# First full version: graph-attention layer with residual and layer norm, edge windows of 128, hand-placed semaphores on five engines

A Trainium2 kernel in raw Bass, reviewed for correctness before it was run.

## The reference

~~~python
import numpy as np
import jax
import jax.numpy as jnp
def _softmax(x, axis=-1):
    return jax.nn.softmax(x, axis=axis)
def _gelu(x):
    return jax.nn.gelu(x, approximate=True)
def _silu(x):
    return jax.nn.silu(x)
def _sigmoid(x):
    return jax.nn.sigmoid(x)
def _layernorm(x, axis=-1, eps=1e-05):
    m = jnp.mean(x, axis=axis, keepdims=True)
    v = jnp.var(x, axis=axis, keepdims=True)
    return (x - m) / jnp.sqrt(v + eps)
def _scatter_add(tgt, idx, src, axis=0):
    return tgt.at[idx].add(src)
def _segment_sum(src, seg, n):
    return jax.ops.segment_sum(src, seg, n)
kernel_name = 'mk_gnn_resnorm_d1_gnn_r64_1eed80'
def setup_inputs(seed: int=0):
    np.random.seed(seed)
    _w = jnp.asarray
    def _rec_inputs():
        import jax
        import jax.numpy as jnp
        _gk = jax.random.key(seed)
        x = -0.0006008 + 1.001 * jax.random.normal(jax.random.fold_in(_gk, 1), (100000, 128), jnp.float32)
        src = jax.random.randint(jax.random.fold_in(_gk, 2), (50000,), 0, 100000, jnp.int32)
        dst = jax.random.randint(jax.random.fold_in(_gk, 3), (50000,), 0, 100000, jnp.int32)
        _o = jnp.argsort(dst, stable=True)
        src = src[_o]
        dst = dst[_o]
        edge_attr_64 = -0.000128692 + 0.999872 * jax.random.normal(jax.random.fold_in(_gk, 12), (50000, 64), jnp.float32)
        return (x, src, dst, edge_attr_64)
    x, src, dst, edge_attr_64 = _rec_inputs()
    def _L0_gnn_setup():
        import jax, jax.numpy as jnp
        import numpy as np
        N_NODES = 20000
        N_EDGES = 10000
        D_NODE = 128
        D_EDGE = 64
        D_OUT = 128
        key = jax.random.key(seed)
        ks = jax.random.split(key, 7)
        feats_node = jax.random.normal(ks[0], (N_NODES, D_NODE), dtype=jnp.float32)
        feats_edge = jax.random.normal(ks[1], (N_EDGES, D_EDGE), dtype=jnp.float32)
        Wn = 0.5 * jax.random.normal(ks[2], (D_OUT, D_NODE), dtype=jnp.float32)
        We = 0.5 * jax.random.normal(ks[3], (D_OUT, D_EDGE), dtype=jnp.float32)
        Wa = 0.5 * jax.random.normal(ks[4], (1, 3 * D_OUT), dtype=jnp.float32)
        src = jax.random.randint(ks[5], (N_EDGES,), 0, N_NODES, dtype=jnp.int32)
        dst = jax.random.randint(ks[6], (N_EDGES,), 0, N_NODES, dtype=jnp.int32)
        return {'feats_node': feats_node, 'feats_edge': feats_edge, 'Wn': Wn, 'We': We, 'Wa': Wa, 'src': src, 'dst': dst}
    _L0_gnn_all = _L0_gnn_setup()
    _L0_gnn_in = {k: v for k, v in _L0_gnn_all.items() if k in ('Wn', 'We', 'Wa')}
    del _L0_gnn_all
    return {'x': x, 'src': src, 'dst': dst, 'edge_attr_64': edge_attr_64, 'L0_gnn_Wn': _L0_gnn_in['Wn'], 'L0_gnn_We': _L0_gnn_in['We'], 'L0_gnn_Wa': _L0_gnn_in['Wa']}
def reference(x, src, dst, edge_attr_64, L0_gnn_Wn, L0_gnn_We, L0_gnn_Wa):
    import jax
    import jax.numpy as jnp
    def _L0_gnn_ref(feats_node, feats_edge, Wn, We, Wa, src, dst):
        import jax, jax.numpy as jnp
        import numpy as np
        N_NODES = 20000
        N_EDGES = 10000
        D_NODE = 128
        D_EDGE = 64
        D_OUT = 128
        n_nodes = feats_node.shape[0]
        d = Wn.shape[0]
        z_node = feats_node @ Wn.T
        z_edge = feats_edge @ We.T
        a_src, a_dst, a_e = (Wa[0, :d], Wa[0, d:2 * d], Wa[0, 2 * d:])
        z_src = z_node[src]
        z_dst = z_node[dst]
        logits = z_src @ a_src + z_dst @ a_dst + z_edge @ a_e
        e = jax.nn.leaky_relu(logits, negative_slope=0.2)
        m = jax.ops.segment_max(e, dst, num_segments=n_nodes)
        ex = jnp.exp(e - m[dst])
        s = jax.ops.segment_sum(ex, dst, num_segments=n_nodes)
        alpha = ex / jnp.where(s[dst] == 0, 1.0, s[dst])
        h = jax.ops.segment_sum(alpha[:, None] * z_src, dst, num_segments=n_nodes)
        return h
    x = _layernorm(x + _L0_gnn_ref(x, edge_attr_64, L0_gnn_Wn, L0_gnn_We, L0_gnn_Wa, src, dst), axis=-1)
    return x
_drawn_inputs = setup_inputs
def setup_inputs(seed=0):
    import zlib
    import numpy as np
    out = dict(_drawn_inputs(seed))
    spreads = {}
    factors = {}
    for name, (base, spread) in spreads.items():
        noise = np.random.default_rng([zlib.crc32(name.encode()), seed]).standard_normal(out[name].shape)
        drawn = base * np.exp(spread * noise) if base else spread * noise
        out[name] = jnp.asarray(drawn.astype(out[name].dtype))
    for name, factor in factors.items():
        out[name] = (out[name] * factor).astype(out[name].dtype)
    return out
~~~

## The kernel

A first version; none has passed the check yet.

The kernel uses the order of `dst` to give each 128-node tile one 128-edge window, found by a two-level search over `dst`. A first block builds the windows, their transposed columns and a `regular` flag. A second block streams groups of 32 tiles through three ring slots. For each tile it gathers source rows, scores the edges, takes a segment softmax with forward and reversed scans, and aggregates with a weighted one-hot matmul. It then projects, adds `x` in PSUM and normalises, with the next group's scoring interleaved into the current group's aggregation.

~~~python
import numpy as np
import concourse.bass as bass
from concourse import mybir
from contextlib import ExitStack
fp32 = mybir.dt.float32
i32 = mybir.dt.int32
ALU = mybir.AluOpType
ACT = mybir.ActivationFunctionType
AX = mybir.AxisListType
P = 128
STEP = 16
RUN = 200
K = 32
Q = 4
QG = K // Q
RING = 3
BIG = 1e38
EPS = 1e-5
SLOPE = 0.2
def gnn_layer(nc, x, src, dst, edge, Wn, We, Wa, out):
    N, D = x.shape
    E, DE = edge.shape
    NT = -(-N // P)
    LAST = N - (NT - 1) * P
    NB = -(-NT // P)
    GF = NT // K
    TT = NT - GF * K
    TQ = -(-TT // Q)
    LOOPS = (GF - 2) // RING
    WR = (E - P) // STEP + 1
    WR16 = WR // 16 * 16
    NR = E // RUN
    assert E % RUN == 0 and E % STEP == 0 and (E - P) % STEP == 0 and D == P and TT > 0
    EP = E // P
    CH = 39
    NCH = EP // CH
    ER = E - EP * P
    assert EP % CH == 0
    windows_src = nc.dram_tensor("windows_src", (WR, P), i32, kind="Internal").ap()
    windows_dst = nc.dram_tensor("windows_dst", (WR, P), i32, kind="Internal").ap()
    windows_edge = nc.dram_tensor("windows_edge", (WR, P), fp32, kind="Internal").ap()
    edge_score = nc.dram_tensor("edge_score", (E,), fp32, kind="Internal").ap()
    tile_rows = nc.dram_tensor("tile_rows", (NB * P, 2 * P + 2), fp32, kind="Internal").ap()
    def overlapped(a, rows, first=0):
        return bass.AP(tensor=a.tensor, offset=first * STEP, ap=[[STEP, rows], [1, P]])
    ctx = ExitStack()
    with ctx:
        def sb(name, shape, dt=fp32):
            return ctx.enter_context(nc.sbuf_tensor(name, shape, dt))
        def pb(name):
            return ctx.enter_context(nc.psum_tensor(name, [P, 512], fp32))
        def sem(name):
            return ctx.enter_context(nc.semaphore(name))
        ident = sb("ident", [P, P])
        ones = sb("ones", [P, P])
        node_iota_i = sb("node_iota_i", [P, P], i32)
        node_iota = sb("node_iota", [P, P])
        first_i = sb("first_i", [P, NB], i32)
        first = sb("first", [P, NB])
        pivots_i = sb("pivots_i", [1, NR], i32)
        pivots = sb("pivots", [1, NR])
        src_rows = sb("src_rows", [P, RING, K, D])
        scratch = src_rows[:, :, :, :].rearrange("p r k d -> p (r k d)")
        taken = [0]
        def carve(width, dt=fp32):
            at = taken[0]
            taken[0] += NB * width
            part = scratch[:, at:at + NB * width]
            return (part if dt == fp32 else part.bitcast(dt)).rearrange("p (b n) -> p b n", b=NB)
        runs = carve(RUN, i32)
        below = carve(max(NR, RUN))
        win_src = carve(P, i32)
        win_dst = carve(P, i32)
        src_f = carve(P)
        rel = carve(P)
        in_tile = carve(P)
        hit = carve(P)
        desc = carve(P)
        count = sb("count", [P, NB])
        run_f = sb("run_f", [P, NB])
        run_i = sb("run_i", [P, NB], i32)
        start_f = sb("start_f", [P, NB])
        start_i = sb("start_i", [P, NB], i32)
        start_r = sb("start_r", [P, NB], i32)
        start_k = sb("start_k", [P, NB], i32)
        win_edge = sb("win_edge", [P, NB, P])
        same = sb("same", [P, NB, P + 2])
        tally = sb("tally", [P, 2])
        verdict = sb("verdict", [1, 2])
        regular = sb("regular", [1, 1], i32)
        src_cols = sb("src_cols", [P, NB, P], i32)
        rel_cols = sb("rel_cols", [P, NB * P])
        wn = sb("wn", [P, D])
        we = sb("we", [P, DE])
        wa = sb("wa", [P, 3])
        wn_t = sb("wn_t", [D, P])
        v_src = sb("v_src", [P, D])
        v_dst = sb("v_dst", [D, P])
        v_edge = sb("v_edge", [P, DE])
        edge_in = sb("edge_in", [P, 2, CH, DE])
        edge_rest = sb("edge_rest", [P, DE])
        score = sb("score", [P, EP])
        score_rest = sb("score_rest", [P, 1])
        minus_half = sb("minus_half", [P, Q])
        x_ring = sb("x_ring", [P, RING, K, D])
        rows_ring = sb("rows_ring", [K, RING, 2 * P + 2])
        index_ring = sb("index_ring", [P, RING, K], i32)
        a_cols = sb("a_cols", [P, RING, K])
        b_cols = sb("b_cols", [P, RING, K])
        ab_cols = sb("ab_cols", [P, RING, K])
        w_cols = sb("w_cols", [P, RING, K])
        x_t = sb("x_t", [D, 2, Q * P])
        select = sb("select", [P, 2, Q * P])
        gather_t = sb("gather_t", [D, 2, Q * P])
        y_ring = sb("y_ring", [P, 4, Q * D])
        junk_a = sb("junk_a", [P, D])
        junk_b = sb("junk_b", [P, P])
        pen = sb("pen", [K, P + 1])
        zt = sb("zt", [K, P])
        z = sb("z", [K, P])
        m_run = sb("m_run", [K, P])
        m_seg = sb("m_seg", [K, P])
        z_sub = sb("z_sub", [K, P])
        ex = sb("ex", [K, P])
        s_run = sb("s_run", [K, P])
        s_seg = sb("s_seg", [K, P])
        s_inv = sb("s_inv", [K, P])
        alpha = sb("alpha", [K, P])
        bn6 = sb("bn6", [P, 2, Q, 6])
        mean_var = sb("mean_var", [P, 2, Q, 2])
        minus_mean = sb("minus_mean", [P, 2, Q])
        var_eps = sb("var_eps", [P, 2, Q])
        rstd = sb("rstd", [P, 2, Q])
        shift = sb("shift", [P, 2, Q])
        xt_bank = pb("xt_bank")
        b_bank = [pb(f"b_bank{i}") for i in range(2)]
        g_bank = [pb(f"g_bank{i}") for i in range(2)]
        y_bank = [pb(f"y_bank{i}") for i in range(2)]
        row_bank = pb("row_bank")
        pivots_in = sem("pivots_in")
        tables_out = sem("tables_out")
        iotas = sem("iotas")
        consts = sem("consts")
        dve = sem("dve")
        pivots_bc = sem("pivots_bc")
        run_ready = sem("run_ready")
        runs_in = sem("runs_in")
        start_ready = sem("start_ready")
        win_src_in = sem("win_src_in")
        win_dst_in = sem("win_dst_in")
        src_f_ready = sem("src_f_ready")
        rel_ready = sem("rel_ready")
        cols_ps = sem("cols_ps")
        cols_sb = sem("cols_sb")
        tally_ready = sem("tally_ready")
        tally_ps = sem("tally_ps")
        with nc.Block() as block:
            @block.sync
            def _(sp):
                sp.dma_start(pivots_i[:, :], dst.rearrange("(a b) -> b a", b=RUN)[0:1, :],
                             allow_slow_non_contiguous=True).then_inc(pivots_in, 16)
                for table, a in ((windows_dst, dst), (windows_src, src)):
                    sp.dma_start(table[0:WR16, :], overlapped(a, WR16)).then_inc(tables_out, 16)
                    sp.dma_start(table[WR16:WR, :], overlapped(a, WR - WR16, WR16)).then_inc(tables_out, 16)
                sp.wait_ge(tables_out, 64)
            @block.gpsimd
            def _(pool):
                nc.gpsimd.iota(first_i[:, :], pattern=[[P * P, NB]], base=0, channel_multiplier=P).then_inc(iotas, 1)
                nc.gpsimd.iota(node_iota_i[:, :], pattern=[[1, P]], base=0, channel_multiplier=0).then_inc(iotas, 1)
                nc.gpsimd.memset(ident[:, :], 0.0).then_inc(iotas, 1)
                nc.gpsimd.memset(minus_half[:, :], -0.5)
                pool.wait_ge(iotas, 3)
                nc.gpsimd.affine_select(out=ident[:, :], in_=ident[:, :], compare_op=ALU.not_equal, fill=1.0,
                                        base=0, pattern=[[-1, P]], channel_multiplier=1).then_inc(iotas, 1)
                pool.wait_ge(run_ready, 1)
                for b in range(NB):
                    pool.indirect_dma_start(
                        out=runs[:, b, :], out_offset=None, in_=dst.rearrange("(a b) -> a b", b=RUN),
                        in_offset=bass.IndirectOffsetOnAxis(ap=run_i[:, b:b + 1], axis=0)).then_inc(runs_in, 16)
                pool.wait_ge(start_ready, 1)
                pool.wait_ge(tables_out, 64)
                for table, win, arrived in ((windows_src, win_src, win_src_in), (windows_dst, win_dst, win_dst_in)):
                    for b in range(NB):
                        pool.indirect_dma_start(
                            out=win[:, b, :], out_offset=None, in_=table[:, :],
                            in_offset=bass.IndirectOffsetOnAxis(ap=start_k[:, b:b + 1], axis=0)).then_inc(arrived, 16)
            @block.tensor
            def _(pe):
                pe.wait_ge(consts, 1)
                nc.tensor.matmul(row_bank[:, 0:NR], ones[0:1, :], pivots[0:1, :], start=True, stop=True).then_inc(pivots_bc, 1)
                pe.wait_ge(iotas, 4)
                n = 0
                for ready, rows in ((src_f_ready, src_f), (rel_ready, rel)):
                    pe.wait_ge(ready, 1)
                    for b in range(NB):
                        if n >= 4:
                            pe.wait_ge(cols_sb, n - 3)
                        bank = (g_bank + y_bank)[n % 4]
                        nc.tensor.transpose(bank[:, 0:P], rows[:, b, :], ident[:, :]).then_inc(cols_ps, 1)
                        n += 1
                pe.wait_ge(tally_ready, 1)
                nc.tensor.matmul(row_bank[0:1, 0:2], ones[:, 0:1], tally[:, :], start=True, stop=True).then_inc(tally_ps, 1)
            @block.scalar
            def _(act):
                for n in range(2 * NB):
                    act.wait_ge(cols_ps, n + 1)
                    bank = (g_bank + y_bank)[n % 4]
                    to = src_cols[:, n, :] if n < NB else rel_cols[:, (n - NB) * P:(n - NB + 1) * P]
                    nc.scalar.activation(to, bank[:, 0:P], ACT.Copy).then_inc(cols_sb, 1)
            @block.vector
            def _(v):
                steps = [0]
                def chain(ins):
                    steps[0] += 1
                    ins.then_inc(dve, 1)
                    v.wait_ge(dve, steps[0])
                nc.vector.memset(ones[:, :], 1.0)
                v.wait_ge(pivots_in, 16)
                nc.vector.tensor_copy(pivots[:, :], pivots_i[:, :]).then_inc(consts, 1)
                v.wait_ge(iotas, 2)
                nc.vector.tensor_copy(node_iota[:, :], node_iota_i[:, :])
                chain(nc.vector.tensor_copy(first[:, :], first_i[:, :]))
                v.wait_ge(pivots_bc, 1)
                chain(nc.vector.tensor_tensor(
                    below[:, :, 0:NR], row_bank[:, 0:NR].rearrange("p (b n) -> p b n", b=1).to_broadcast([P, NB, NR]),
                    first[:, :].rearrange("p (b n) -> p b n", n=1).to_broadcast([P, NB, NR]), ALU.is_lt))
                chain(nc.vector.tensor_reduce(count[:, :], below[:, :, 0:NR], axis=AX.X, op=ALU.add))
                chain(nc.vector.tensor_scalar(run_f[:, :], count[:, :], -1.0, 0.0, ALU.add, ALU.max))
                nc.vector.tensor_copy(run_i[:, :], run_f[:, :]).then_inc(run_ready, 1)
                v.wait_ge(runs_in, 16 * NB)
                chain(nc.vector.tensor_tensor(
                    below[:, :, 0:RUN], runs[:, :, :],
                    first[:, :].rearrange("p (b n) -> p b n", n=1).to_broadcast([P, NB, RUN]), ALU.is_lt))
                chain(nc.vector.tensor_reduce(count[:, :], below[:, :, 0:RUN], axis=AX.X, op=ALU.add))
                chain(nc.vector.scalar_tensor_tensor(out=start_f[:, :], in0=run_f[:, :], scalar=float(RUN),
                                                     in1=count[:, :], op0=ALU.mult, op1=ALU.add))
                chain(nc.vector.tensor_copy(start_i[:, :], start_f[:, :]))
                shift_bits = STEP.bit_length() - 1
                chain(nc.vector.tensor_single_scalar(start_r[:, :], start_i[:, :], shift_bits, op=ALU.arith_shift_right))
                nc.vector.tensor_single_scalar(start_k[:, :], start_r[:, :], float(WR - 1), op=ALU.min).then_inc(start_ready, 1)
                v.wait_ge(win_src_in, 16 * NB)
                nc.vector.tensor_copy(src_f[:, :, :], win_src[:, :, :]).then_inc(src_f_ready, 1)
                v.wait_ge(win_dst_in, 16 * NB)
                nc.vector.tensor_tensor(
                    rel[:, :, :], win_dst[:, :, :],
                    first[:, :].rearrange("p (b n) -> p b n", n=1).to_broadcast([P, NB, P]), ALU.subtract).then_inc(rel_ready, 1)
                v.wait_ge(rel_ready, 1)
                nc.vector.memset(same[:, :, 0:P + 2], 0.0)
                chain(nc.vector.tensor_single_scalar(in_tile[:, :, :], rel[:, :, :], 0.0, op=ALU.is_ge))
                chain(nc.vector.tensor_tensor(same[:, :, 1:P], rel[:, :, 1:P], rel[:, :, 0:P - 1], ALU.is_equal))
                chain(nc.vector.tensor_tensor(desc[:, :, 1:P], rel[:, :, 1:P], rel[:, :, 0:P - 1], ALU.is_lt))
                chain(nc.vector.scalar_tensor_tensor(out=hit[:, :, :], in0=rel[:, :, :], scalar=float(P),
                                                     in1=in_tile[:, :, :], op0=ALU.is_lt, op1=ALU.mult))
                nc.vector.tensor_reduce(tally[:, 0:1], hit[:, :, :], axis=AX.XY, op=ALU.add)
                nc.vector.tensor_reduce(tally[:, 1:2], desc[:, :, 1:P], axis=AX.XY, op=ALU.add).then_inc(tally_ready, 1)
                v.wait_ge(tally_ps, 1)
                chain(nc.vector.tensor_copy(verdict[:, :], row_bank[0:1, 0:2]))
                chain(nc.vector.tensor_single_scalar(verdict[:, 1:2], verdict[:, 1:2], 0.0, op=ALU.is_equal))
                chain(nc.vector.scalar_tensor_tensor(out=regular[:, :], in0=verdict[:, 0:1], scalar=float(E),
                                                     in1=verdict[:, 1:2], op0=ALU.is_equal, op1=ALU.mult))
        weights_in = sem("weights_in")
        weights_ps = sem("weights_ps")
        weights_sb = sem("weights_sb")
        edge_arrived = [sem(f"edge_arrived{i}") for i in range(2)]
        edge_rest_in = sem("edge_rest_in")
        edge_used = sem("edge_used")
        edge_mul = sem("edge_mul")
        score_ready = sem("score_ready")
        score_out = sem("score_out")
        table_out = sem("table_out")
        same_out = sem("same_out")
        win_edge_in = sem("win_edge_in")
        x_in = [sem(f"x_in{i}") for i in range(RING)]
        x_zero = sem("x_zero")
        rows_in = [sem(f"rows_in{i}") for i in range(RING)]
        src_in = [[sem(f"src_in{i}_{q}") for q in range(QG)] for i in range(RING)]
        index_ready = sem("index_ready")
        xt_ps = sem("xt_ps")
        xt_sb = sem("xt_sb")
        b_ready = sem("b_ready")
        cols_done = sem("cols_done")
        sel_ready = sem("sel_ready")
        g_ps = sem("g_ps")
        g_sb = sem("g_sb")
        y_ps = sem("y_ps")
        stats_ready = sem("stats_ready")
        pow_done = sem("pow_done")
        rstd_ready = sem("rstd_ready")
        normed = sem("normed")
        stored = [sem(f"stored{i}") for i in range(4)]
        ab_ready = sem("ab_ready")
        ab_row = sem("ab_row")
        rowstep = sem("rowstep")
        ROWSTEPS = 8
        sub_ready = sem("sub_ready")
        ex_ready = sem("ex_ready")
        alpha_ready = sem("alpha_ready")
        alpha_col = sem("alpha_col")
        w_ready = sem("w_ready")
        bn_step = sem("bn_step")
        def quads(g):
            return [min(Q, TT - Q * s) for s in range(TQ)] if g is None else [Q] * QG
        class Group:
            def __init__(self, i, slot):
                self.i, self.slot = i, slot
                self.n = i * RING + slot
                self.tail = isinstance(i, int) and self.n == GF
                self.sizes = [min(Q, TT - Q * s) for s in range(TQ)] if self.tail else [Q] * QG
                self.tiles = sum(self.sizes)
            def exists(self):
                return not isinstance(self.i, int) or self.n <= GF
            def after(self, k):
                s = self.slot + k
                return Group(self.i + s // RING, s % RING)
        def over_groups(eng, body):
            with eng.Fori(0, LOOPS) as i:
                for slot in range(RING):
                    body(Group(i, slot))
            for n in range(LOOPS * RING, GF + 1):
                body(Group(n // RING, n % RING))
        def load_x(sp, g):
            rows = g.tiles if not g.tail else g.tiles - 1
            sp.dma_start(x_ring[:, g.slot, 0:rows, :],
                         x[bass.ds(g.n * (K * P), rows * P), :].rearrange("(k p) d -> p k d", p=P)).then_inc(x_in[g.slot], 16)
            if g.tail:
                sp.wait_ge(x_zero, 1)
                sp.dma_start(x_ring[0:LAST, g.slot, rows, :], x[N - LAST:N, :]).then_inc(x_in[g.slot], 16)
        def load_rows(sp, g):
            sp.dma_start(rows_ring[:, g.slot, :], tile_rows[bass.ds(g.n * K, K), :]).then_inc(rows_in[g.slot], 16)
        def x_count(g):
            return (g.i + 1) * 16 + (16 if g.tail else 0)
        def fast_sync(sp):
            sp.dma_start(wn[:, :], Wn[:, :]).then_inc(weights_in, 16)
            sp.dma_start(we[:, :], We[:, :]).then_inc(weights_in, 16)
            sp.dma_start(wa[:, :], Wa.rearrange("a (k d) -> d (a k)", k=3), allow_slow_non_contiguous=True).then_inc(weights_in, 16)
            edge_v = edge[0:EP * P, :].rearrange("(p t) d -> p t d", t=EP)
            for c in range(NCH):
                if c >= 2:
                    sp.wait_ge(edge_used, c - 1)
                sp.dma_start(edge_in[:, c % 2, :, :], edge_v[:, c * CH:(c + 1) * CH, :]).then_inc(edge_arrived[c % 2], 16)
                if c == 1:
                    sp.dma_start(edge_rest[0:ER, :], edge[EP * P:E, :]).then_inc(edge_rest_in, 16)
                    load_x(sp, Group(0, 0))
                    load_x(sp, Group(0, 1))
            sp.wait_ge(score_ready, 1)
            sp.dma_start(edge_score[0:EP * P].rearrange("(p t) -> p t", t=EP), score[:, :]).then_inc(score_out, 16)
            sp.dma_start(edge_score[EP * P:E].rearrange("(p t) -> p t", t=1), score_rest[0:ER, :]).then_inc(score_out, 16)
            tile_v = tile_rows.rearrange("(b p) c -> p b c", p=P)
            sp.dma_start(tile_v[:, :, 0:P + 2], same[:, :, :]).then_inc(same_out, 16)
            sp.wait_ge(score_out, 32)
            sp.dma_start(windows_edge[0:WR16, :], overlapped(edge_score, WR16)).then_inc(table_out, 16)
            sp.dma_start(windows_edge[WR16:WR, :], overlapped(edge_score, WR - WR16, WR16)).then_inc(table_out, 16)
            sp.wait_ge(win_edge_in, 16 * NB)
            sp.dma_start(tile_v[:, :, P + 2:2 * P + 2], win_edge[:, :, :]).then_inc(same_out, 16)
            sp.wait_ge(same_out, 32)
            load_rows(sp, Group(0, 0))
            load_rows(sp, Group(0, 1))
            def body(g):
                ahead = g.after(2)
                if ahead.exists():
                    sp.wait_ge(y_ps, QG * g.n)
                    sp.wait_ge(alpha_ready, g.n)
                    load_x(sp, ahead)
                    load_rows(sp, ahead)
                for s, tiles in enumerate(g.sizes):
                    sp.wait_ge(normed, QG * g.n + s + 1)
                    row = (g.n * K + s * Q) * P
                    whole = tiles - 1 if g.tail and s == TQ - 1 else tiles
                    sp.dma_start(out[bass.ds(row, whole * P), :].rearrange("(k p) d -> p k d", p=P),
                                 y_ring[:, s % 4, 0:whole * D].rearrange("p (k d) -> p k d", d=D)).then_inc(stored[s % 4], 16)
                    if whole < tiles:
                        sp.dma_start(out[N - LAST:N, :],
                                     y_ring[0:LAST, s % 4, whole * D:tiles * D]).then_inc(stored[s % 4], 16)
            over_groups(sp, body)
            uses = [0] * 4
            for n in range(GF + 1):
                for s in range(TQ if n == GF else QG):
                    uses[s % 4] += 16
            uses[(TQ - 1) % 4] += 16
            for k in range(4):
                sp.wait_ge(stored[k], uses[k])
        def fast_gpsimd(pool):
            def gather(g, s):
                if s == 0:
                    nc.gpsimd.tensor_copy(index_ring[:, g.slot, 0:g.tiles],
                                          src_cols[:, :, :].rearrange("p b q -> p (b q)")[:, bass.ds(g.n * K, g.tiles)]
                                          ).then_inc(index_ready, 1)
                    pool.wait_ge(index_ready, g.n + 1)
                for k in range(s * Q, s * Q + g.sizes[s]):
                    pool.indirect_dma_start(
                        out=src_rows[:, g.slot, k, :], out_offset=None, in_=x[:, :],
                        in_offset=bass.IndirectOffsetOnAxis(ap=index_ring[:, g.slot, k:k + 1], axis=0)
                    ).then_inc(src_in[g.slot][s], 16)
            tail = Group(GF // RING, GF % RING)
            for n in range(2):
                for s in range(QG):
                    gather(Group(0, n), s)
                if n == 0:
                    pool.wait_ge(table_out, 32)
                    for b in range(NB):
                        pool.indirect_dma_start(
                            out=win_edge[:, b, :], out_offset=None, in_=windows_edge[:, :],
                            in_offset=bass.IndirectOffsetOnAxis(ap=start_k[:, b:b + 1], axis=0)).then_inc(win_edge_in, 16)
            def body(g):
                ahead = g.after(2)
                if ahead.exists():
                    pool.wait_ge(g_ps, QG * g.n)
                    if ahead.tail:
                        pool.wait_ge(y_ps, QG * g.n)
                        nc.gpsimd.memset(x_ring[:, ahead.slot, ahead.tiles - 1, :], 0.0).then_inc(x_zero, 1)
                for s in range(max(len(g.sizes), len(ahead.sizes) if ahead.exists() else 0)):
                    if ahead.exists() and s < len(ahead.sizes):
                        gather(ahead, s)
                    if s < len(g.sizes):
                        n = QG * g.n + s
                        t = g.sizes[s]
                        pool.wait_ge(stats_ready, n + 1)
                        nc.gpsimd.tensor_tensor(rstd[:, s % 2, 0:t], var_eps[:, s % 2, 0:t],
                                                minus_half[:, 0:t], ALU.pow).then_inc(pow_done, 1)
                        pool.wait_ge(pow_done, n + 1)
                        nc.gpsimd.tensor_tensor(shift[:, s % 2, 0:t], minus_mean[:, s % 2, 0:t],
                                                rstd[:, s % 2, 0:t], ALU.mult).then_inc(rstd_ready, 1)
            over_groups(pool, body)
        def pe_transpose(pe, g, q):
            n = QG * g.n + q
            if q == 0:
                pe.wait_ge(x_in[g.slot], x_count(g))
            pe.wait_ge(xt_sb, n)
            for k in range(g.sizes[q]):
                last = nc.tensor.transpose(xt_bank[:, k * P:(k + 1) * P], x_ring[:, g.slot, q * Q + k, :], ident[:, :])
            last.then_inc(xt_ps, 1)
        def pe_b(pe, g, q):
            n = QG * g.n + q
            w = g.sizes[q] * P
            pe.wait_ge(xt_sb, n + 1)
            if isinstance(n, int):
                if n >= 2:
                    pe.wait_ge(cols_done, n - 1)
            else:
                pe.wait_ge(cols_done, n - 1)
            nc.tensor.matmul(b_bank[q % 2][:, 0:w], v_dst[:, :], x_t[:, q % 2, 0:w], start=True, stop=True).then_inc(b_ready, 1)
        def act_xt(act, g, q):
            n = QG * g.n + q
            w = g.sizes[q] * P
            act.wait_ge(xt_ps, n + 1)
            if not isinstance(n, int) or n >= 2:
                act.wait_ge(b_ready, n - 1)
            nc.scalar.activation(x_t[:, q % 2, 0:w], xt_bank[:, 0:w], ACT.Copy).then_inc(xt_sb, 1)
        def dve_cols(v, g, q):
            n = QG * g.n + q
            v.wait_ge(src_in[g.slot][q], (g.i + 1) * 64 if not g.tail else g.i * 64 + 16 * g.sizes[q])
            for k in range(q * Q, q * Q + g.sizes[q]):
                nc.vector.tensor_tensor_reduce(out=junk_a[:, :], in0=src_rows[:, g.slot, k, :], in1=v_src[:, :],
                                               scale=1.0, scalar=0.0, op0=ALU.mult, op1=ALU.add,
                                               accum_out=a_cols[:, g.slot, k:k + 1])
            v.wait_ge(b_ready, n + 1)
            for k in range(q * Q, q * Q + g.sizes[q]):
                j = k - q * Q
                last = nc.vector.scalar_tensor_tensor(
                    out=junk_b[:, :], in0=node_iota[:, :], scalar=rel_cols[:, bass.ds(g.n * K + k, 1)],
                    in1=b_bank[q % 2][:, j * P:(j + 1) * P], op0=ALU.is_equal, op1=ALU.mult,
                    accum_out=b_cols[:, g.slot, k:k + 1])
            last.then_inc(cols_done, 1)
        def dve_ab(v, g):
            v.wait_ge(cols_done, QG * g.n + len(g.sizes))
            t = g.tiles
            nc.vector.tensor_tensor(ab_cols[:, g.slot, 0:t], a_cols[:, g.slot, 0:t], b_cols[:, g.slot, 0:t],
                                    ALU.add).then_inc(ab_ready, 1)
        def pe_ab_rows(pe, g):
            pe.wait_ge(ab_ready, g.n + 1)
            nc.tensor.transpose(row_bank[0:g.tiles, 0:P], ab_cols[:, g.slot, 0:g.tiles], ident[:, :]).then_inc(ab_row, 1)
        def dve_rows_max(v, g):
            t = g.tiles
            base = ROWSTEPS * g.n
            kept = rows_ring[0:t, g.slot, 0:P + 1]
            v.wait_ge(rows_in[g.slot], (g.i + 1) * 16)
            nc.vector.tensor_scalar(pen[0:t, :], kept, -1.0, BIG, ALU.add, ALU.mult)
            v.wait_ge(ab_row, g.n + 1)
            nc.vector.tensor_tensor(zt[0:t, :], row_bank[0:t, 0:P], rows_ring[0:t, g.slot, P + 2:2 * P + 2],
                                    ALU.add).then_inc(rowstep, 1)
            v.wait_ge(rowstep, base + 1)
            nc.vector.scalar_tensor_tensor(out=z[0:t, :], in0=zt[0:t, :], scalar=SLOPE, in1=zt[0:t, :],
                                           op0=ALU.mult, op1=ALU.max).then_inc(rowstep, 1)
            v.wait_ge(rowstep, base + 2)
            nc.vector.tensor_tensor_scan(m_run[0:t, :], pen[0:t, 0:P], z[0:t, :], 0.0, ALU.add, ALU.max).then_inc(rowstep, 1)
            v.wait_ge(rowstep, base + 3)
            nc.vector.tensor_tensor_scan(m_seg[0:t, ::-1], pen[0:t, P:0:-1], m_run[0:t, ::-1], 0.0,
                                         ALU.add, ALU.max).then_inc(rowstep, 1)
            v.wait_ge(rowstep, base + 4)
            nc.vector.tensor_tensor(z_sub[0:t, :], z[0:t, :], m_seg[0:t, :], ALU.subtract).then_inc(sub_ready, 1)
        def act_exp(act, g):
            act.wait_ge(sub_ready, g.n + 1)
            nc.scalar.activation(ex[0:g.tiles, :], z_sub[0:g.tiles, :], ACT.Exp).then_inc(ex_ready, 1)
        def dve_rows_sum(v, g):
            t = g.tiles
            base = ROWSTEPS * g.n
            v.wait_ge(ex_ready, g.n + 1)
            nc.vector.tensor_tensor_scan(s_run[0:t, :], rows_ring[0:t, g.slot, 0:P], ex[0:t, :], 0.0,
                                         ALU.mult, ALU.add).then_inc(rowstep, 1)
            v.wait_ge(rowstep, base + 5)
            nc.vector.tensor_tensor_scan(s_seg[0:t, ::-1], rows_ring[0:t, g.slot, P:0:-1], s_run[0:t, ::-1], 0.0,
                                         ALU.mult, ALU.max).then_inc(rowstep, 1)
            v.wait_ge(rowstep, base + 6)
            nc.vector.scalar_tensor_tensor(out=s_run[0:t, :], in0=s_seg[0:t, :], scalar=0.0, in1=s_seg[0:t, :],
                                           op0=ALU.is_equal, op1=ALU.add).then_inc(rowstep, 1)
            v.wait_ge(rowstep, base + 7)
            nc.vector.reciprocal(s_inv[0:t, :], s_run[0:t, :]).then_inc(rowstep, 1)
            v.wait_ge(rowstep, base + 8)
            nc.vector.tensor_tensor(alpha[0:t, :], ex[0:t, :], s_inv[0:t, :], ALU.mult).then_inc(alpha_ready, 1)
        def pe_alpha_cols(pe, g):
            pe.wait_ge(alpha_ready, g.n + 1)
            t = g.tiles
            nc.tensor.transpose(row_bank[:, 256:256 + t], alpha[0:t, :], ident[0:t, 0:t]).then_inc(alpha_col, 1)
        def act_w(act, g):
            act.wait_ge(alpha_col, g.n + 1)
            nc.scalar.activation(w_cols[:, g.slot, 0:g.tiles], row_bank[:, 256:256 + g.tiles], ACT.Copy).then_inc(w_ready, 1)
        def dve_select(v, g, s):
            n = QG * g.n + s
            if s >= 2:
                v.wait_ge(g_ps, n - 1)
            else:
                v.wait_ge(g_ps, QG * g.n)
            for k in range(g.sizes[s]):
                col = s * Q + k
                last = nc.vector.tensor_scalar(
                    select[:, s % 2, k * P:(k + 1) * P], node_iota[:, :], rel_cols[:, bass.ds(g.n * K + col, 1)],
                    w_cols[:, g.slot, col:col + 1], ALU.is_equal, ALU.mult)
            last.then_inc(sel_ready, 1)
        def pe_gather(pe, g, s):
            n = QG * g.n + s
            pe.wait_ge(sel_ready, n + 1)
            pe.wait_ge(g_sb, QG * g.n + max(s - 1, 0))
            for k in range(g.sizes[s]):
                last = nc.tensor.matmul(g_bank[s % 2][:, k * P:(k + 1) * P], src_rows[:, g.slot, s * Q + k, :],
                                        select[:, s % 2, k * P:(k + 1) * P], start=True, stop=True)
            last.then_inc(g_ps, 1)
        def act_gather(act, g, s):
            n = QG * g.n + s
            w = g.sizes[s] * P
            act.wait_ge(g_ps, n + 1)
            act.wait_ge(y_ps, QG * g.n + max(s - 1, 0))
            nc.scalar.activation(gather_t[:, s % 2, 0:w], g_bank[s % 2][:, 0:w], ACT.Copy).then_inc(g_sb, 1)
        def pe_residual(pe, g, s):
            t = g.sizes[s]
            pe.wait_ge(normed, QG * g.n + max(s - 1, 0))
            nc.tensor.matmul(y_bank[s % 2][:, 0:t * D], ident[:, :],
                             x_ring[:, g.slot, s * Q:s * Q + t, :].rearrange("p k d -> p (k d)"), start=True, stop=False)
        def pe_project(pe, g, s):
            n = QG * g.n + s
            pe.wait_ge(g_sb, n + 1)
            t = g.sizes[s]
            for k in range(t):
                last = nc.tensor.matmul(y_bank[s % 2][:, k * D:(k + 1) * D], gather_t[:, s % 2, k * P:(k + 1) * P],
                                        wn_t[:, :], start=False, stop=(k == t - 1))
            last.then_inc(y_ps, 1)
        def dve_stats(v, g, s):
            n = QG * g.n + s
            t = g.sizes[s]
            v.wait_ge(y_ps, n + 1)
            for k in range(t):
                last = nc.vector.bn_stats(bn6[:, s % 2, k, :], y_bank[s % 2][:, k * D:(k + 1) * D])
            last.then_inc(bn_step, 1)
            v.wait_ge(bn_step, 2 * n + 1)
            for k in range(t):
                last = nc.vector.bn_aggr(mean_var[:, s % 2, k, :], bn6[:, s % 2, k, :])
            last.then_inc(bn_step, 1)
            v.wait_ge(bn_step, 2 * n + 2)
            nc.vector.tensor_scalar(minus_mean[:, s % 2, 0:t], mean_var[:, s % 2, 0:t, 0], -1.0, None, ALU.mult)
            nc.vector.tensor_scalar(var_eps[:, s % 2, 0:t], mean_var[:, s % 2, 0:t, 1], EPS, None, ALU.add).then_inc(stats_ready, 1)
        def act_norm(act, g, s):
            n = QG * g.n + s
            act.wait_ge(rstd_ready, n + 1)
            act.wait_ge(stored[s % 4], 16 * (QG // 4 * g.n + s // 4))
            for k in range(g.sizes[s]):
                last = nc.scalar.activation(y_ring[:, s % 4, k * D:(k + 1) * D], y_bank[s % 2][:, k * D:(k + 1) * D],
                                            ACT.Identity, scale=rstd[:, s % 2, k:k + 1], bias=shift[:, s % 2, k:k + 1])
            last.then_inc(normed, 1)
        def fast_tensor(pe):
            pe.wait_ge(weights_in, 48)
            nc.tensor.transpose(g_bank[0][:, 0:P], wn[:, :], ident[:, :]).then_inc(weights_ps, 1)
            nc.tensor.matmul(g_bank[1][:, 0:D], wa[:, 0:1].to_broadcast([P, P]), wn[:, :], start=True, stop=True).then_inc(weights_ps, 1)
            nc.tensor.matmul(y_bank[0][:, 0:P], wn[:, :], wa[:, 1:2].to_broadcast([P, P]), start=True, stop=True).then_inc(weights_ps, 1)
            nc.tensor.matmul(y_bank[1][:, 0:DE], wa[:, 2:3].to_broadcast([P, P]), we[:, :], start=True, stop=True).then_inc(weights_ps, 1)
            pe.wait_ge(weights_sb, 4)
            zero = Group(0, 0)
            for q in range(QG):
                pe_transpose(pe, zero, q)
                pe_b(pe, zero, q)
            pe_ab_rows(pe, zero)
            pe_alpha_cols(pe, zero)
            def body(g):
                nxt = g.after(1)
                nq = len(nxt.sizes) if nxt.exists() else 0
                for s in range(len(g.sizes)):
                    pe_gather(pe, g, s)
                    if 2 * s < nq:
                        pe_transpose(pe, nxt, 2 * s)
                    pe_residual(pe, g, s)
                    if 2 * s < nq:
                        pe_b(pe, nxt, 2 * s)
                    if 2 * s + 1 < nq:
                        pe_transpose(pe, nxt, 2 * s + 1)
                    pe_project(pe, g, s)
                    if 2 * s + 1 < nq:
                        pe_b(pe, nxt, 2 * s + 1)
                    if s == 4 and nq:
                        pe_ab_rows(pe, nxt)
                    if s == 6 and nq:
                        pe_alpha_cols(pe, nxt)
            over_groups(pe, body)
        def fast_scalar(act):
            for n, (to, bank, w) in enumerate(((wn_t, g_bank[0], P), (v_src, g_bank[1], D), (v_dst, y_bank[0], P), (v_edge, y_bank[1], DE))):
                act.wait_ge(weights_ps, n + 1)
                nc.scalar.activation(to[:, :], bank[:, 0:w], ACT.Copy).then_inc(weights_sb, 1)
            zero = Group(0, 0)
            for q in range(QG):
                act_xt(act, zero, q)
            act_exp(act, zero)
            act_w(act, zero)
            def body(g):
                nxt = g.after(1)
                nq = len(nxt.sizes) if nxt.exists() else 0
                for s in range(len(g.sizes)):
                    if 2 * s < nq:
                        act_xt(act, nxt, 2 * s)
                    act_gather(act, g, s)
                    if 2 * s + 1 < nq:
                        act_xt(act, nxt, 2 * s + 1)
                    if s:
                        act_norm(act, g, s - 1)
                    if s == 5 and nq:
                        act_exp(act, nxt)
                    if s == 7 and nq:
                        act_w(act, nxt)
                act_norm(act, g, len(g.sizes) - 1)
            over_groups(act, body)
        def fast_vector(v):
            v.wait_ge(weights_sb, 4)
            for c in range(NCH):
                v.wait_ge(edge_arrived[c % 2], 16 * (c // 2 + 1))
                nc.vector.tensor_tensor(
                    edge_in[:, c % 2, :, :], edge_in[:, c % 2, :, :],
                    v_edge[:, :].rearrange("p (t d) -> p t d", t=1).to_broadcast([P, CH, DE]), ALU.mult).then_inc(edge_mul, 1)
                v.wait_ge(edge_mul, c + 1)
                nc.vector.tensor_reduce(score[:, c * CH:(c + 1) * CH], edge_in[:, c % 2, :, :], axis=AX.X,
                                        op=ALU.add).then_inc(edge_used, 1)
            v.wait_ge(edge_rest_in, 16)
            nc.vector.tensor_tensor_reduce(out=junk_a[0:ER, 0:DE], in0=edge_rest[0:ER, :], in1=v_edge[0:ER, :],
                                           scale=1.0, scalar=0.0, op0=ALU.mult, op1=ALU.add,
                                           accum_out=score_rest[0:ER, :]).then_inc(score_ready, 1)
            zero = Group(0, 0)
            for q in range(QG):
                dve_cols(v, zero, q)
            dve_ab(v, zero)
            dve_rows_max(v, zero)
            dve_rows_sum(v, zero)
            def body(g):
                nxt = g.after(1)
                nq = len(nxt.sizes) if nxt.exists() else 0
                v.wait_ge(w_ready, g.n + 1)
                dve_select(v, g, 0)
                for s in range(len(g.sizes)):
                    for q in (2 * s, 2 * s + 1):
                        if q < nq:
                            dve_cols(v, nxt, q)
                    if s + 1 < len(g.sizes):
                        dve_select(v, g, s + 1)
                    if nq:
                        if s == 4:
                            dve_ab(v, nxt)
                        if s == 5:
                            dve_rows_max(v, nxt)
                        if s == 6:
                            dve_rows_sum(v, nxt)
                    dve_stats(v, g, s)
            over_groups(v, body)
        with nc.Block() as block:
            @block.sync
            def _(sp):
                ok = sp.value_load(regular[0:1, 0:1], min_val=0, max_val=1)
                with sp.If(ok):
                    fast_sync(sp)
            @block.gpsimd
            def _(pool):
                ok = pool.value_load(regular[0:1, 0:1], min_val=0, max_val=1)
                with pool.If(ok):
                    fast_gpsimd(pool)
            @block.tensor
            def _(pe):
                ok = pe.value_load(regular[0:1, 0:1], min_val=0, max_val=1)
                with pe.If(ok):
                    fast_tensor(pe)
            @block.scalar
            def _(act):
                ok = act.value_load(regular[0:1, 0:1], min_val=0, max_val=1)
                with act.If(ok):
                    fast_scalar(act)
            @block.vector
            def _(v):
                ok = v.value_load(regular[0:1, 0:1], min_val=0, max_val=1)
                with v.If(ok):
                    fast_vector(v)
_INS = ["x", "src", "dst", "edge_attr_64", "L0_gnn_Wn", "L0_gnn_We", "L0_gnn_Wa"]
def kernel(**inputs):
    import numpy as _np
    import concourse.bacc as _bacc
    from concourse import mybir as _mybir
    from concourse.bass_utils import run_bass_kernel_spmd as _run
    nc = _bacc.Bacc("TRN2", target_bir_lowering=False, num_devices=1)
    arrays, args = {}, []
    for name in _INS:
        a = _np.ascontiguousarray(inputs[name])
        arrays[f"in_{name}"] = a
        args.append(nc.dram_tensor(f"in_{name}", a.shape, _mybir.dt.from_np(a.dtype), kind="ExternalInput").ap())
    out = nc.dram_tensor("out_0", tuple(inputs["x"].shape), _mybir.dt.float32, kind="ExternalOutput").ap()
    gnn_layer(nc, *args, out)
    r = _run(nc, [arrays], core_ids=[0])
    return r.results[0]["out_0"]
~~~

## The check

The check is the build for the chip, then a run in the instruction-level simulator with its race detector on. The run must end, and the outputs must be finite and agree with the reference within bounds. The ways it can end:

A. it passes
B. a data race: two accesses to the same memory (SBUF, PSUM or DRAM) that nothing orders, a PSUM bank conflict among them
C. a semaphore race: a wait that different increments can meet, or an increment or clear that is not ordered with a wait and can change what the wait sees
D. deadlock or hang: instructions wait on each other for ever, whether the build finds the cycle, the simulator stops, or the run times out
E. NaN or inf turns up in an output or on the way
F. wrong values: finite, but they differ from the reference by more than the check allows
G. a read of memory that was never written or still holds another tile's data, or an access out of bounds
H. the build refuses the kernel: no space, an operand or instruction that the hardware rules do not allow, or a check of the builder such as low-precision accumulation
I. the chip stops the program with an error

## The review, before the run

**Sizes.** NT=782, LAST=32, NB=7, GF=24, TT=14 (quads 4,4,4,2), LOOPS=7. The loop covers groups 0–20, and 21–24 are unrolled. SBUF stays well under 208 KiB: `src_rows` and `x_ring` take 48 KiB each and `edge_in` about 20 KiB. The carved scratch uses 7·1346=9422 of 12288 words. PSUM is exactly eight banks. About 87 semaphores are used.

**Window search.** `run_f*200+count` is the first edge of the tile. It is rounded down to a multiple of 16 and clamped to 3117, whose window ends at edge 49999. A tile may hold 113 edges against a mean of 64, so `regular` should be 1. Padding tiles clamp to the last window and get no hits. Every gather index is in range.

**Block 1 ordering.** Dependent Vector steps go through `chain`. The 14 transposes rotate four banks with `pe.wait_ge(cols_sb, n - 3)`. `tables_out` is awaited at its full total of 64 and each gather set at 112. Scratch aliases `src_rows`, but its last uses precede the block boundary.

**Rings.**
- `x_ring` and `rows_ring`: loading g+2 overwrites slot g−1. `sp.wait_ge(y_ps, QG * g.n)` and `sp.wait_ge(alpha_ready, g.n)` cover the last readers.
- `src_rows` and `index_ring`: `pool.wait_ge(g_ps, QG * g.n)` covers the PE reads. It also covers the Vector reads and the old gathers, through `src_in`, `cols_done`, `alpha_ready` and `sel_ready`.
- `src_in` counts 64 per use. The tail expects 8·64+16·size, which matches its gathers.
- Tail `x_in[0]`: nine loads plus one extra make 160, equal to `x_count`. The extra load waits for `x_zero`.
- `y_ring`: `act.wait_ge(stored[s % 4], 16 * (QG // 4 * g.n + s // 4))` leaves one store in flight per slot. The final counts are 784 and 800, and both are awaited.

**PSUM.** `xt_bank` waits for `xt_sb`, `b_bank` for `cols_done` n−1, `g_bank` for `g_sb`, and `y_bank` for `normed`. Since `normed` follows the Pool's `rstd` work, it also protects the two-deep `bn6`, `var_eps`, `rstd` and `shift`. `row_bank` alternates owners through `ab_ready`, `ab_row`, `alpha_ready`, `alpha_col` and `w_ready`. The residual starts the whole bank and the projections add with `start=False`. The Trainium skill's PSUM page says a first matmul clears written bits over its bank, and no other matmul enters that bank in between. Several `start=True` outputs in `xt_bank` or `g_bank` are safe because none accumulates.

**Deadlock.** Steps s=0 to 7 were walked on all engines. The next group's quads finish by s=3. Its `dve_ab` and `pe_ab_rows` fall at s=4, max and exp at s=5, sum and alpha transpose at s=6, and `act_w` at s=7. Each wait has its producer earlier in the interleaving. In the prologue, `table_out` depends only on the edge phase, so the Pool's wait there ends. Group 23 into the tail (nq=4) also closes.

**Same-engine hazards.** Vector read-after-write is guarded by `dve`, `rel_ready`, `edge_mul`, `rowstep`, `bn_step` and `cols_done`. Only `junk_a` and `junk_b` are rewritten without a wait. Nothing reads them, and the VectorE queue is strict FIFO.

**Numerics.** `pen` is 0 or −1e38, so neither scan overflows. Column 128 of `same` is 0, which starts the reversed scan cleanly. exp gets arguments ≤ 0 and the sums are at least 1 for real segments. Padded rows have variance 0 plus eps. The weight folding, one-hot lookup and projection match the reference. All 100000 rows are stored.

**Least trusted.** Operand forms that only the builder can confirm: `ALU.pow` as a GpSimd `tensor_tensor`, register-held pointer scalars such as `rel_cols[:, bass.ds(g.n * K + k, 1)]`, and the reversed views `m_seg[0:t, ::-1]` and `pen[0:t, P:0:-1]`. After these comes `accum_out` on `scalar_tensor_tensor`, which must sum although `op1` is a multiply. No line of code closes these points, but no stated rule forbids them.

Chances: A 0.53, B 0.10, C 0.03, D 0.05, E 0.03, F 0.06, G 0.04, H 0.14, I 0.02.

Forecast: A

## The result

The version failed with a data race.

~~~text
RaceCondition: Single-core race (core 0)
WRITE(junk_a) without proper synchronization with prior op WRITE(junk_a) which is DVE instruction #47, but this WRITE is only synchronized with DVE instructions through #45.
Prior Instruction I-3816 : DVE TENSOR_TENSOR_REDUCE wait:S[edge_rest_in]>=16 out=[dt.float32@junk_a_set:[[128, 80], [1, 64]], dt.float32@score_rest_set:[[1, 80], [1, 1]]] in=[dt.float32@edge_rest_set:[[64, 80], [1, 64]], dt.float32@v_edge_set:[[64, 80], [1, 64]], 0, 1] isa_opcode=174 verify=True op_name=TENSOR_TENSOR_REDUCE rd1_en=True subdim=0 shape=CustomDveShape.TTSS imm2=0.0 row=1 perf_max=0 stateful=False 
Current Instruction I-3818 : DVE TENSOR_TENSOR_REDUCE wait:S[src_in0_0]>=64 out=[dt.float32@junk_a_set:[[128, 128], [1, 128]], dt.float32@a_cols_set:[[96, 128], [1, 1]]] in=[dt.float32@src_rows_set:[[12288, 128], [1, 128]], dt.float32@v_src_set:[[128, 128], [1, 128]], 0, 1] isa_opcode=174 verify=True op_name=TENSOR_TENSOR_REDUCE rd1_en=True subdim=0 shape=CustomDveShape.TTSS imm2=0.0 row=1 perf_max=0 stateful=False 
~~~

## The repair

A later version passed the same check. Against the failing version:

~~~diff
--- before.py
+++ after.py
@@ -105,6 +105,7 @@
         x_ring = sb("x_ring", [P, RING, K, D])
         rows_ring = sb("rows_ring", [K, RING, 2 * P + 2])
         index_ring = sb("index_ring", [P, RING, K], i32)
+        rel_ring = sb("rel_ring", [P, RING, K])
         a_cols = sb("a_cols", [P, RING, K])
         b_cols = sb("b_cols", [P, RING, K])
         ab_cols = sb("ab_cols", [P, RING, K])
@@ -113,8 +114,8 @@
         select = sb("select", [P, 2, Q * P])
         gather_t = sb("gather_t", [D, 2, Q * P])
         y_ring = sb("y_ring", [P, 4, Q * D])
-        junk_a = sb("junk_a", [P, D])
-        junk_b = sb("junk_b", [P, P])
+        junk_a = sb("junk_a", [P, 4, Q, D], mybir.dt.bfloat16)
+        junk_b = sb("junk_b", [P, 4, Q, P], mybir.dt.bfloat16)
         pen = sb("pen", [K, P + 1])
         zt = sb("zt", [K, P])
         z = sb("z", [K, P])
@@ -275,6 +276,7 @@
         rows_in = [sem(f"rows_in{i}") for i in range(RING)]
         src_in = [[sem(f"src_in{i}_{q}") for q in range(QG)] for i in range(RING)]
         index_ready = sem("index_ready")
+        rel_copied = sem("rel_copied")
         xt_ps = sem("xt_ps")
         xt_sb = sem("xt_sb")
         b_ready = sem("b_ready")
@@ -298,8 +300,9 @@
         alpha_col = sem("alpha_col")
         w_ready = sem("w_ready")
         bn_step = sem("bn_step")
-        def quads(g):
-            return [min(Q, TT - Q * s) for s in range(TQ)] if g is None else [Q] * QG
+        def at_least(eng, sem, value):
+            if not isinstance(value, int) or value > 0:
+                eng.wait_ge(sem, value)
         class Group:
             def __init__(self, i, slot):
                 self.i, self.slot = i, slot
@@ -313,7 +316,9 @@
                 s = self.slot + k
                 return Group(self.i + s // RING, s % RING)
         def over_groups(eng, body):
-            with eng.Fori(0, LOOPS) as i:
+            for n in range(RING):
+                body(Group(0, n))
+            with eng.Fori(1, LOOPS) as i:
                 for slot in range(RING):
                     body(Group(i, slot))
             for n in range(LOOPS * RING, GF + 1):
@@ -358,12 +363,12 @@
             def body(g):
                 ahead = g.after(2)
                 if ahead.exists():
-                    sp.wait_ge(y_ps, QG * g.n)
-                    sp.wait_ge(alpha_ready, g.n)
+                    at_least(sp, y_ps, QG * g.n)
+                    at_least(sp, alpha_ready, g.n)
                     load_x(sp, ahead)
                     load_rows(sp, ahead)
                 for s, tiles in enumerate(g.sizes):
-                    sp.wait_ge(normed, QG * g.n + s + 1)
+                    at_least(sp, normed, QG * g.n + s + 1)
                     row = (g.n * K + s * Q) * P
                     whole = tiles - 1 if g.tail and s == TQ - 1 else tiles
                     sp.dma_start(out[bass.ds(row, whole * P), :].rearrange("(k p) d -> p k d", p=P),
@@ -404,9 +409,9 @@
             def body(g):
                 ahead = g.after(2)
                 if ahead.exists():
-                    pool.wait_ge(g_ps, QG * g.n)
+                    at_least(pool, g_ps, QG * g.n)
                     if ahead.tail:
-                        pool.wait_ge(y_ps, QG * g.n)
+                        at_least(pool, y_ps, QG * g.n)
                         nc.gpsimd.memset(x_ring[:, ahead.slot, ahead.tiles - 1, :], 0.0).then_inc(x_zero, 1)
                 for s in range(max(len(g.sizes), len(ahead.sizes) if ahead.exists() else 0)):
                     if ahead.exists() and s < len(ahead.sizes):
@@ -425,44 +430,43 @@
             n = QG * g.n + q
             if q == 0:
                 pe.wait_ge(x_in[g.slot], x_count(g))
-            pe.wait_ge(xt_sb, n)
+            at_least(pe, xt_sb, n)
             for k in range(g.sizes[q]):
                 last = nc.tensor.transpose(xt_bank[:, k * P:(k + 1) * P], x_ring[:, g.slot, q * Q + k, :], ident[:, :])
             last.then_inc(xt_ps, 1)
         def pe_b(pe, g, q):
             n = QG * g.n + q
             w = g.sizes[q] * P
-            pe.wait_ge(xt_sb, n + 1)
-            if isinstance(n, int):
-                if n >= 2:
-                    pe.wait_ge(cols_done, n - 1)
-            else:
-                pe.wait_ge(cols_done, n - 1)
+            at_least(pe, xt_sb, n + 1)
+            at_least(pe, cols_done, n - 1)
             nc.tensor.matmul(b_bank[q % 2][:, 0:w], v_dst[:, :], x_t[:, q % 2, 0:w], start=True, stop=True).then_inc(b_ready, 1)
         def act_xt(act, g, q):
             n = QG * g.n + q
             w = g.sizes[q] * P
             act.wait_ge(xt_ps, n + 1)
-            if not isinstance(n, int) or n >= 2:
-                act.wait_ge(b_ready, n - 1)
+            at_least(act, b_ready, n - 1)
             nc.scalar.activation(x_t[:, q % 2, 0:w], xt_bank[:, 0:w], ACT.Copy).then_inc(xt_sb, 1)
         def dve_cols(v, g, q):
             n = QG * g.n + q
+            if q == 0:
+                nc.vector.tensor_copy(rel_ring[:, g.slot, 0:g.tiles],
+                                      rel_cols[:, bass.ds(g.n * K, g.tiles)]).then_inc(rel_copied, 1)
+                v.wait_ge(rel_copied, g.n + 1)
             v.wait_ge(src_in[g.slot][q], (g.i + 1) * 64 if not g.tail else g.i * 64 + 16 * g.sizes[q])
             for k in range(q * Q, q * Q + g.sizes[q]):
-                nc.vector.tensor_tensor_reduce(out=junk_a[:, :], in0=src_rows[:, g.slot, k, :], in1=v_src[:, :],
+                nc.vector.tensor_tensor_reduce(out=junk_a[:, q % 4, k % Q, :], in0=src_rows[:, g.slot, k, :], in1=v_src[:, :],
                                                scale=1.0, scalar=0.0, op0=ALU.mult, op1=ALU.add,
                                                accum_out=a_cols[:, g.slot, k:k + 1])
-            v.wait_ge(b_ready, n + 1)
+            at_least(v, b_ready, n + 1)
             for k in range(q * Q, q * Q + g.sizes[q]):
                 j = k - q * Q
                 last = nc.vector.scalar_tensor_tensor(
-                    out=junk_b[:, :], in0=node_iota[:, :], scalar=rel_cols[:, bass.ds(g.n * K + k, 1)],
+                    out=junk_b[:, q % 4, k % Q, :], in0=node_iota[:, :], scalar=rel_ring[:, g.slot, k:k + 1],
                     in1=b_bank[q % 2][:, j * P:(j + 1) * P], op0=ALU.is_equal, op1=ALU.mult,
                     accum_out=b_cols[:, g.slot, k:k + 1])
             last.then_inc(cols_done, 1)
         def dve_ab(v, g):
-            v.wait_ge(cols_done, QG * g.n + len(g.sizes))
+            at_least(v, cols_done, QG * g.n + len(g.sizes))
             t = g.tiles
             nc.vector.tensor_tensor(ab_cols[:, g.slot, 0:t], a_cols[:, g.slot, 0:t], b_cols[:, g.slot, 0:t],
                                     ALU.add).then_inc(ab_ready, 1)
@@ -508,7 +512,7 @@
             v.wait_ge(rowstep, base + 8)
             nc.vector.tensor_tensor(alpha[0:t, :], ex[0:t, :], s_inv[0:t, :], ALU.mult).then_inc(alpha_ready, 1)
         def pe_alpha_cols(pe, g):
-            pe.wait_ge(alpha_ready, g.n + 1)
+            at_least(pe, alpha_ready, g.n + 1)
             t = g.tiles
             nc.tensor.transpose(row_bank[:, 256:256 + t], alpha[0:t, :], ident[0:t, 0:t]).then_inc(alpha_col, 1)
         def act_w(act, g):
@@ -516,20 +520,17 @@
             nc.scalar.activation(w_cols[:, g.slot, 0:g.tiles], row_bank[:, 256:256 + g.tiles], ACT.Copy).then_inc(w_ready, 1)
         def dve_select(v, g, s):
             n = QG * g.n + s
-            if s >= 2:
-                v.wait_ge(g_ps, n - 1)
-            else:
-                v.wait_ge(g_ps, QG * g.n)
+            at_least(v, g_ps, n - 1)
             for k in range(g.sizes[s]):
                 col = s * Q + k
                 last = nc.vector.tensor_scalar(
-                    select[:, s % 2, k * P:(k + 1) * P], node_iota[:, :], rel_cols[:, bass.ds(g.n * K + col, 1)],
+                    select[:, s % 2, k * P:(k + 1) * P], node_iota[:, :], rel_ring[:, g.slot, col:col + 1],
                     w_cols[:, g.slot, col:col + 1], ALU.is_equal, ALU.mult)
             last.then_inc(sel_ready, 1)
         def pe_gather(pe, g, s):
             n = QG * g.n + s
             pe.wait_ge(sel_ready, n + 1)
-            pe.wait_ge(g_sb, QG * g.n + max(s - 1, 0))
+            at_least(pe, g_sb, n - 1)
             for k in range(g.sizes[s]):
                 last = nc.tensor.matmul(g_bank[s % 2][:, k * P:(k + 1) * P], src_rows[:, g.slot, s * Q + k, :],
                                         select[:, s % 2, k * P:(k + 1) * P], start=True, stop=True)
@@ -537,17 +538,18 @@
         def act_gather(act, g, s):
             n = QG * g.n + s
             w = g.sizes[s] * P
-            act.wait_ge(g_ps, n + 1)
-            act.wait_ge(y_ps, QG * g.n + max(s - 1, 0))
+            at_least(act, g_ps, n + 1)
+            at_least(act, y_ps, n - 1)
             nc.scalar.activation(gather_t[:, s % 2, 0:w], g_bank[s % 2][:, 0:w], ACT.Copy).then_inc(g_sb, 1)
         def pe_residual(pe, g, s):
             t = g.sizes[s]
-            pe.wait_ge(normed, QG * g.n + max(s - 1, 0))
+            n = QG * g.n + s
+            at_least(pe, normed, n - 1)
             nc.tensor.matmul(y_bank[s % 2][:, 0:t * D], ident[:, :],
                              x_ring[:, g.slot, s * Q:s * Q + t, :].rearrange("p k d -> p (k d)"), start=True, stop=False)
         def pe_project(pe, g, s):
             n = QG * g.n + s
-            pe.wait_ge(g_sb, n + 1)
+            at_least(pe, g_sb, n + 1)
             t = g.sizes[s]
             for k in range(t):
                 last = nc.tensor.matmul(y_bank[s % 2][:, k * D:(k + 1) * D], gather_t[:, s % 2, k * P:(k + 1) * P],
@@ -556,7 +558,7 @@
         def dve_stats(v, g, s):
             n = QG * g.n + s
             t = g.sizes[s]
-            v.wait_ge(y_ps, n + 1)
+            at_least(v, y_ps, n + 1)
             for k in range(t):
                 last = nc.vector.bn_stats(bn6[:, s % 2, k, :], y_bank[s % 2][:, k * D:(k + 1) * D])
             last.then_inc(bn_step, 1)
@@ -570,7 +572,7 @@
         def act_norm(act, g, s):
             n = QG * g.n + s
             act.wait_ge(rstd_ready, n + 1)
-            act.wait_ge(stored[s % 4], 16 * (QG // 4 * g.n + s // 4))
+            at_least(act, stored[s % 4], 16 * (QG // 4 * g.n + s // 4))
             for k in range(g.sizes[s]):
                 last = nc.scalar.activation(y_ring[:, s % 4, k * D:(k + 1) * D], y_bank[s % 2][:, k * D:(k + 1) * D],
                                             ACT.Identity, scale=rstd[:, s % 2, k:k + 1], bias=shift[:, s % 2, k:k + 1])
@@ -645,7 +647,7 @@
                 nc.vector.tensor_reduce(score[:, c * CH:(c + 1) * CH], edge_in[:, c % 2, :, :], axis=AX.X,
                                         op=ALU.add).then_inc(edge_used, 1)
             v.wait_ge(edge_rest_in, 16)
-            nc.vector.tensor_tensor_reduce(out=junk_a[0:ER, 0:DE], in0=edge_rest[0:ER, :], in1=v_edge[0:ER, :],
+            nc.vector.tensor_tensor_reduce(out=junk_a[0:ER, 3, 3, 0:DE], in0=edge_rest[0:ER, :], in1=v_edge[0:ER, :],
                                            scale=1.0, scalar=0.0, op0=ALU.mult, op1=ALU.add,
                                            accum_out=score_rest[0:ER, :]).then_inc(score_ready, 1)
             zero = Group(0, 0)
~~~

## Which parts matter

Each of these was run through the same check:

- only the part of the repair at lines 108 to 302 (from `a_cols = sb("a_cols", [P, RING, K])`) of the failing version: was refused by the build ("IndexError: slice (Some(0), Some(64), None) for dimension 1 is out of range [0, 4] for [128, 4, 4, 128] /   line 719, in kernel: gnn_layer(nc, *args, out) /   line 701, in gnn_layer: @block.vector")
- the repair without its part at lines 428 to 456 (from `pe.wait_ge(xt_sb, n)`) of the failing version: was refused by the build ("AssertionError: custom_op TENSOR_TENSOR_REDUCE: free size mismatch: AP[0] has 128 elements per partition, AP[1] has 2048 elements per partition /   line 701, in gnn_layer: @block.vector /   line 705, in _: fast_vector(v)")
- the repair without its part at lines 460 to 522 (from `out=junk_b[:, :], in0=node_iota[:, :], scalar=rel_cols[:, bass.ds(g.n `) of the failing version: was refused by the build ("AssertionError: scalar_tensor_tensor free size mismatch: AP[0] has 2048 elements per partition, AP[1] has 128 elements per partition /   line 703, in gnn_layer: @block.vector /   line 707, in _: fast_vector(v)")
- the repair without its part at lines 526 to 545 (from `select[:, s % 2, k * P:(k + 1) * P], node_iota[:, :], rel_cols[:, bass`) of the failing version: passed the check
- the repair without its part at lines 550 to 648 (from `pe.wait_ge(g_sb, n + 1)`) of the failing version: was refused by the build ("IndexError: slice (Some(0), Some(64), None) for dimension 1 is out of range [0, 4] for [128, 4, 4, 128] /   line 718, in kernel: gnn_layer(nc, *args, out) /   line 700, in gnn_layer: @block.vector")

## Why

The fault is one scratch destination that several Vector instructions write with no wait between the writes. `junk_a` is the unused full-width output of every `tensor_tensor_reduce`; the wanted result goes to `accum_out`.

In `fast_vector` the edge remainder writes `out=junk_a[0:ER, 0:DE]` and increments `score_ready`, which Vector never waits on. The prologue's `dve_cols(v, zero, 0)` comes next. It waits only on `v.wait_ge(src_in[g.slot][q], ...)`, then writes `out=junk_a[:, :]`.

The numbers in the message can be counted out. Block 1 issues 26 Vector instructions, and the edge loop issues two for each of ten chunks, #27 to #46. The last chunk's multiply is #45, and `v.wait_ge(edge_mul, c + 1)` waits on it. The last `tensor_reduce` is #46 and the remainder reduce is #47. Vector has waited on neither, which gives "only synchronized with DVE instructions through #45".

The current instruction waits for `src_in0_0` at 64, so it is the prologue's q=0, k=0. That wait cannot stand in for an order after #47. The Pool issues group 0's gathers before its `table_out` wait, so nothing in them depends on the scores.

The message names only the first pair. The same defect recurs inside each quad: up to four reduces write one `junk_a`, and up to four `scalar_tensor_tensor` write one `junk_b` (two of each in the tail's last quad), with no wait from one to the next.

These lines of the repair remove it:

- `junk_a` and `junk_b` become `[P, 4, Q, ...]`, indexed `[:, q % 4, k % Q, :]`, so the instructions of one quad write different bytes.
- The edge remainder moves to `junk_a[0:ER, 3, 3, 0:DE]`, away from the first quad's slots. Quad 3 of the prologue writes that slot, but by then Vector has waited on `b_ready` for quad 2, whose matmul the PE issued after `cols_done` reached 1, so quad 0 and the remainder before it were complete.
- A quad's slots are reused four quads later, and existing waits cover that. When `junk_a` is written for quad 4 of the prologue, Vector has already waited on `b_ready` for quad 3. The PE issued that matmul after `cols_done` reached 2, so quads 0 and 1 were complete.
- `v.wait_ge(rel_copied, g.n + 1)` also waits on a Vector copy that follows #47. By itself it would order the reported pair but not the writes inside a quad (not run).

The first three points put order or distance between all these writes, so they do remove the race. No line of the kernel reads those bytes, however, so no output value depends on separating them.

The partial runs decide little. Four combinations were refused by the build, each with a shape or index error from the new `junk_a` or `junk_b` shape meeting old indexing. They show that the shape and the indices must change together. They do not test the `rel_ring` and `at_least` lines in the same parts.

The repair without its part at lines 526 to 545 passed. The `rel_ring` scalar in `dve_select` and the changed waits in `pe_gather`, `act_gather` and `pe_residual` are therefore not needed for a pass with the rest of the repair in place.

No run separates the peeled first trip in `over_groups`, the other `at_least` lines, the `rel_ring` scalar in `dve_cols`, or bfloat16 for the scratch. None of them is needed to explain this message. Whether an earlier form of them would have failed later is not settled.

## On a chip

Probably no harm: nothing in the code reads `junk_a` or `junk_b`, and the results go to `score_rest`, `a_cols` and `b_cols`, so overlapping writes could only mix bytes nobody uses. The Trainium skill's "VectorE: DVE Perf Modes" page measures stale data for an unwaited read after a write on one engine and reports nothing for a write after a write. The judgement rests on the code; no chip run is shown.

## The review in hindsight

The review found the right buffers and dismissed them: "Only `junk_a` and `junk_b` are rewritten without a wait. Nothing reads them, and the VectorE queue is strict FIFO." It named the cause but chose A, with B at 0.10.

Two things were assumed there. One was that issue order on one engine counts as order for the race detector. The other was that a race nobody reads is not reported. The check's race ending is about two accesses to the same memory that nothing orders, and harmlessness is not part of that.

The code argued against the first assumption. Vector waits on its own increments through `chain`, `edge_mul`, `rowstep` and `bn_step`. Those waits guard reads after writes, so they are a hint and not a proof for two writes, but they would be needless if queue order alone were enough. The review's sentence on Vector hazards covered read-after-write and treated write-after-write as free.

Listing the Vector writers of `junk_a` in order would have shown it. The remainder reduce increments `score_ready`, which only Sync waits on, and the next writer waits on `src_in`, which does not depend on it.

The places the review trusted least were operand forms. The register-held `rel_cols` scalar in `dve_select` was still present in a partial run that passed.

## What to carry to other kernels

When semaphores are placed by hand, list every Vector writer of each scratch or throwaway output, including the full-width output beside an `accum_out`, and find a wait or an explicit drain between each pair of writers of the same bytes, even though they are on one engine. Queue order on the Vector engine did not satisfy the race detector, and neither did the absence of a reader. Give such outputs rotating slots, and count that an existing wait covers the previous writer by the time a slot comes round again.
